# Two attention layers followed by top-2 mixture-of-experts routing over 4096 tokens

A Trainium2 kernel in raw Bass, and a series of changes to it. Each change is traced through the code, then its result is given.

The first layer handles eight batches of 512 tokens. It normalises each batch, projects queries, keys and values, runs masked attention in four head-group steps of eight units, and adds an int8-style feed-forward branch. Its batch body is unrolled into 32 slots, and the pool, scalar, vector and tensor engines each walk those slots while preparing batch `b + 2` beside the attention of batch `b`. Counting semaphores such as `dma_x`, `dve_xn`, `pe_xnT` and `act_xnT` order the shared buffers `xb`, `xn` and the PSUM tile `misc`; each wait names a cumulative count. The second layer computes attention and routing and scatters rows by expert, after which `experts` runs the gated expert products tile by tile and `combine` adds the two results per token.

## The inputs

The reference program's inputs, by name, type and shape:

~~~text
L0_attn_x: float32 [8, 512, 128]
L0_attn_w_in: float32 [384, 128]
L0_attn_b_in: float32 [384]
L0_attn_w_out: float32 [128, 128]
L0_attn_b_out: float32 [128]
L0_ffn_weight_q: int8 [128, 128]
L0_ffn_weight_scale: float32 [128]
L0_ffn_bias: float32 [128]
L1_attn_Wk: float32 [128, 128]
L1_attn_bk: float32 [128]
L1_attn_Wq: float32 [128, 128]
L1_attn_bq: float32 [128]
L1_attn_Wv: float32 [128, 128]
L1_attn_bv: float32 [128]
L1_ffn_norm_scale: float32 [128]
L1_ffn_w_router: float32 [8, 128]
L1_ffn_w_up: float32 [8, 512, 128]
L1_ffn_w_down: float32 [8, 128, 256]
~~~

## The kernel

This version passes the check below. Parts that the changes do not touch are left out, as marked.

~~~python
from contextlib import ExitStack
import concourse.bass as bass
from concourse import mybir
F32 = mybir.dt.float32
BF16 = mybir.dt.bfloat16
I32 = mybir.dt.int32
U32 = mybir.dt.uint32
ALU = mybir.AluOpType
ACT = mybir.ActivationFunctionType
AX = mybir.AxisListType
P = 128
NB = 8
T = 512
NT = T // P
H = 16
HD = P // H
HG = 4
STEPS = H // HG
UNITS = 2 * NT
SLOTS = STEPS * UNITS
MAGIC = 12582912.0
NEG = -1e30
ONE_PAIR = 1.0 + 16256 / 2 ** 23
QTERMS = (0, 0, 0, 1, 1, 2)
KTERMS = (0, 1, 2, 0, 1, 0)
NTERM = len(QTERMS)
MROW = NTERM * HD
QRUNS = ((0, 3, 0), (3, 2, 1), (5, 1, 2))
KRUNS = ((0, 3), (3, 2), (5, 1))
NLOAD = 2 * (len(QRUNS) + len(KRUNS) + 1)
# ... lines 31 to 33 left out
def piece_of(k):
    short, j = k % 2 == 0, k // 2
    return ((0, NT - 1) if short else (1, NT - 2))[j // HG], j % HG
def bank_of(step, n, banks):
    return banks[n % 2 if len(banks) == 2 else (2 * UNITS * step + n) % len(banks)]
def ahead(u, first):
    if first and u < UNITS // 2:
# ... lines 41 to 44 left out
def layer0(nc, ctx, x, w_inT, b_in, w_outT, b_out, wqT, wscale, fbias, x1_dram, buf, later):
    parts_dram = nc.dram_tensor("parts_dram", [NB + 1, 2, 3, P, T], BF16).ap()
    base_dram = nc.dram_tensor("base_dram", [NB + 1, P, NT, P], F32).ap()
    def sb(name, shape, dt=F32):
        return ctx.enter_context(nc.sbuf_tensor(name, shape, dt))
    def sem(name):
        return ctx.enter_context(nc.semaphore(name))
# ... lines 52 to 61 left out
    bsum_row = sb("bsum_row", [P, P])
    ident = buf["ident"]
    ident16 = sb("ident16", [P, P], BF16)
    mask = sb("mask", [P, 2, P], BF16)
    mask_lo, mask_hi = mask[:, 0, :], mask[:, 1, :]
    mhalf = sb("mhalf", [P, NT])
    xb = sb("xb", [P, NT, P])
    stats = sb("stats", [P, NT, 6])
    mv = sb("mv", [P, NT, 2])
# ... lines 71 to 99 left out
    ctxT = sb("ctxT", [P, T])
    x1s, dma_x1 = buf["x1s"], buf["x1_stored"]
    A = [ctx.enter_context(nc.psum_tensor(f"A{i}", [P, 512], F32)) for i in range(2)]
    SB = [ctx.enter_context(nc.psum_tensor(f"SB{i}", [P, 2, 512], F32)) for i in range(2)]
    PV = ctx.enter_context(nc.psum_tensor("PV", [P, 512], F32))
    misc = ctx.enter_context(nc.psum_tensor("misc", [P, 512], F32))
# ... lines 106 to 122 left out
    NCONST = 8
    MASKS = (1, 3, 5, 6)
    NMASK = MASKS[-1]
    def batches(eng, body):
        body(0, 0, True, False)
        with eng.Fori(0, (NB - 2) // 2) as i:
            body(2 * i + 1, 1, False, False)
            body(2 * i + 2, 0, False, False)
        body(NB - 1, 1, False, True)
    block = ctx.enter_context(nc.Block())
    @block.sync
    def _(sp):
        def wait(sem, value):
            sp.wait_ge(sem, value)
            if not isinstance(value, int):
                sp.sem_inc(sp_passed)
        xv = x.rearrange("b (i p) d -> b p i d", p=P)
        x1v = x1_dram.rearrange("b (i p) d -> b p i d", p=P)
        def load_x(g):
            sp.dma_start(xb[:], xv[g]).then_inc(dma_x, 16)
        def store_parts(g, which):
            tile, done, ready = ((qp, dma_pq, pool_q3), (kp, dma_pk, pool_k3))[which]
# ... lines 145 to 164 left out
        def place_max(step, hg, pg):
# ... lines 166 to 168 left out
            for par in range(2):
                r0 = 64 * par + MROW
                sp.dma_start(Qs[pg][r0:r0 + 2, 2 * hg:2 * hg + 2, :],
                             mT[4 * par:4 * par + 4, hg % 2, :]).then_inc(dma_m, 16)
        sp.dma_start(xb[:], xv[0]).then_inc(dma_x, 16)
        sp.dma_start(w_in[:], w_inT).then_inc(dma_w, 16)
        sp.dma_start(w_out[:], w_outT).then_inc(dma_w, 16)
# ... lines 176 to 198 left out
        def body(b, p, first, last):
            o = 1 - p
            if not last:
# ... lines 202 to 204 left out
                if not first:
                    wait(pe_B, SLOTS * b)
                load_q(b + 1, o)
            place_max(STEPS * b + 1, 1, p)
            if not last:
                load_k(b + 1, o)
            if not first:
                wait(dma_base_w, 16 * b)
                sp.dma_start(base_r[:], base_dram[b - 1]).then_inc(dma_base_r, 16)
            place_max(STEPS * b + 2, 2, p)
            if not first:
                wait(dve_x1, b)
                sp.dma_start(x1v[b - 1], x1s[:]).then_inc(dma_x1, 16)
            place_max(STEPS * b + 3, 3, p)
            if not last:
                store_parts(b + 2, 0)
                place_max(STEPS * b + 4, 0, o)
                store_parts(b + 2, 1)
                wait(pool_b2, b + 3)
                sp.dma_start(base_dram[b + 2], base2[:]).then_inc(dma_base_w, 16)
        batches(sp, body)
        wait(dma_x1, 16 * 2)
        for i in range(2):
            sp.dma_start(buf["xb"][i][:], x1v[i]).then_inc(dma_later, 16)
        for dst, src in later:
            sp.dma_start(dst[:], src).then_inc(dma_later, 16)
        wait(dve_x1, NB - 1)
        sp.dma_start(base_r[:], base_dram[NB - 1]).then_inc(dma_base_r, 16)
        wait(dve_x1, NB)
        sp.dma_start(x1v[NB - 1], x1s[:]).then_inc(dma_x1, 16)
        wait(dma_base_w, 16 * (NB + 1))
        wait(dma_stack, 16 * NLOAD * NB)
        wait(dma_later, 16 * (2 + len(later)))
    @block.gpsimd
    def _(pool):
        def wait(sem, value):
            pool.wait_ge(sem, value)
            if not isinstance(value, int):
                pool.sem_inc(pool_passed)
        pool.memset(ident[:], 0.0).then_inc(pool_const, 1)
        pool.memset(ident16[:], 0.0).then_inc(pool_const, 1)
        pool.memset(mask_lo, 0.0).then_inc(pool_const, 1)
        pool.memset(mask_hi, 0.0).then_inc(pool_const, 1)
        pool.memset(mhalf[:], -0.5).then_inc(pool_const, 1)
        wait(pool_const, 5)
        for m in (ident, ident16):
            pool.affine_select(out=m[:], in_=m[:], compare_op=ALU.not_equal, fill=1.0, base=0,
                               pattern=[[-1, P]], channel_multiplier=1).then_inc(pool_const, 1)
        pool.affine_select(out=mask_lo, in_=mask_lo, compare_op=ALU.is_ge, fill=NEG, base=0,
                           pattern=[[1, P]], channel_multiplier=-1).then_inc(pool_const, 1)
        pool.affine_select(out=mask_hi, in_=mask_hi, compare_op=ALU.is_ge, fill=NEG, base=0,
# ... lines 256 to 258 left out
        def fill_k(i):
            pool.memset(Ks[i][:].bitcast(F32), ONE_PAIR).then_inc(pool_fill, 1)
        fill_q(0)
        def rstd_of(g):
            wait(dve_ag, NT * (g + 1))
            pool.tensor_scalar(veps[:], mv[:, :, 1], 1e-5, None, ALU.add).then_inc(pool_ve, 1)
            wait(pool_ve, g + 1)
            pool.tensor_tensor(rstd[:], veps[:], mhalf[:], ALU.pow).then_inc(pool_rs, 1)
        def base_x(g):
            wait(dve_xn, NT * (g + 1))
            if not (isinstance(g, int) and g == 0):
                wait(pool_b1, g)
            pool.tensor_tensor(base0[:], xb[:], xn[:], ALU.add).then_inc(pool_b0, 1)
        def quant_scale(g):
            wait(dve_xr, g + 1)
# ... lines 274 to 304 left out
                wait(last, 16 * g)
            pool.tensor_tensor(tile[:, 2, :], r[:], tile[:, 1, :], ALU.subtract).then_inc(done, 1)
        def masks(b, hg, kt):
            wait(act_exp, SLOTS * b + UNITS * hg + 2 * kt + 2)
            if kt > 0:
                blk = Pb[:, kt, :, 0:P]
                pool.affine_select(out=blk, in_=blk, compare_op=ALU.is_ge, fill=0.0, base=0,
                                   pattern=[[0, HG], [1, P]], channel_multiplier=-1).then_inc(pool_mask, 1)
            if kt < NT - 1:
                w = window(kt)[1]
                blk = Pb[:, kt, :, w - P:w]
                pool.affine_select(out=blk, in_=blk, compare_op=ALU.is_ge, fill=0.0, base=0,
                                   pattern=[[0, HG], [-1, P]], channel_multiplier=1).then_inc(pool_mask, 1)
        rstd_of(0)
        base_x(0)
        fill_k(0)
        quant_scale(0)
        rest(0, 0)
        third(0, 0)
        rest(0, 1)
        rstd_of(1)
        third(0, 1)
        fill_k(1)
        quant_clip(0)
        quant_int(0)
        rest(1, 0)
        rest(1, 1)
        third(1, 0)
        third(1, 1)
        wait(dve_const, 2)
        base_bias(0)
        base_x(1)
        base_ffn(0)
        quant_scale(1)
        quant_clip(1)
        quant_int(1)
        fill_q(1)
        base_bias(1)
        base_ffn(1)
        def body(b, p, first, last):
            g = b + 2
            for u in range(SLOTS):
                if not last:
                    if u == 8:
                        rstd_of(g)
                    if u == 14:
                        base_x(g)
# ... lines 352 to 370 left out
        batches(pool, body)
        for dst, value in ((buf["tri"], 1.0), (buf["ones"], 1.0), (buf["mhalf"], -0.5)):
            pool.memset(dst[:], value).then_inc(pool_later, 1)
        wait(pool_later, 3)
        pool.affine_select(out=buf["tri"][:], in_=buf["tri"][:], compare_op=ALU.is_gt, fill=0.0, base=0,
                           pattern=[[1, P]], channel_multiplier=-1).then_inc(pool_later, 1)
    @block.scalar
    def _(act):
        act.wait_ge(dma_w, 16 * NCONST)
        SC = float(HD) ** -0.5
# ... lines 381 to 384 left out
        def evac_q(g):
            act.wait_ge(pe_q, g + 1)
            if isinstance(g, int) and g == 0:
                act.wait_ge(act_bq, 1)
            else:
                act.wait_ge(pool_rq, g)
                act.wait_ge(dma_pq, 16 * g)
# ... lines 392 to 412 left out
        def exp(b, u):
            hg, kt, half = u // UNITS, (u % UNITS) // 2, u % 2
            w = window(kt)[1]
            act.wait_ge(pe_B, SLOTS * b + u + 1)
            if not (isinstance(b, int) and b == 0 and hg == 0) and half == 0:
                act.wait_ge(pe_PV, NT * (STEPS * b + hg - 1) + kt + 1)
# ... lines 419 to 440 left out
        def body(b, p, first, last):
            for u in range(SLOTS):
                exp(b, u)
                if u % UNITS == 4 and not (first and u == 4):
                    evac_pv(STEPS * b + u // UNITS - 1, (u // UNITS - 1) % STEPS)
                if (u % UNITS == 2 if u >= UNITS or not first else u == 3) and not (last and u // UNITS == STEPS - 1):
                    evac_mT(STEPS * b + u // UNITS + 1, (u // UNITS + 1) % STEPS)
                if u == 12 and not first:
                    evac_ctxT(b - 1)
                if not last:
                    if u == 16:
                        evac_xnT(b + 2, p)
                    if u == 20:
                        evac_q(b + 2)
                    if u == 22:
                        evac_k(b + 2)
                    if u == 23:
                        second(b + 2, 0)
                    if u == 24:
                        evac_xqT(b + 2)
                    if u == 25:
                        second(b + 2, 1)
        batches(act, body)
        evac_pv(STEPS * NB - 1, STEPS - 1)
        evac_ctxT(NB - 1)
    @block.vector
    def _(dve):
        def bn(g, tiles):
            dve.wait_ge(dma_x, 16 * (g + 1))
            for i in tiles:
                nc.vector.bn_stats(stats[:, i, :], xb[:, i, :]).then_inc(dve_bn, 1)
        def ag(g):
            for i in range(NT):
                dve.wait_ge(dve_bn, NT * g + i + 1)
                if not isinstance(g, int):
                    dve.sem_inc(dve_passed)
                nc.vector.bn_aggr(mv[:, i, :], stats[:, i, :]).then_inc(dve_ag, 1)
        def norm(g, tiles):
            if 0 in tiles:
                dve.wait_ge(pool_rs, g + 1)
                if not (isinstance(g, int) and g == 0):
                    dve.wait_ge(pe_xnT, g)
                    dve.wait_ge(pool_t1, NT * g)
            for i in tiles:
                nc.vector.tensor_scalar(xn[:, i, :], xb[:, i, :], mv[:, i, 0:1], rstd[:, i:i + 1],
                                        ALU.subtract, ALU.mult).then_inc(dve_xn, 1)
        def absmax(g):
            dve.wait_ge(dve_xn, NT * (g + 1))
            nc.vector.tensor_reduce(amax[:], xn[:], AX.X, ALU.max, apply_absolute_value=True).then_inc(dve_amax, 1)
        def scales(g):
            dve.wait_ge(dve_amax, g + 1)
            if not (isinstance(g, int) and g == 0):
                dve.wait_ge(dve_ffn, NT * g)
            nc.vector.tensor_scalar(xscale[:], amax[:], 1e-6, 1.0 / 127.0, ALU.max, ALU.mult).then_inc(dve_xs, 1)
            dve.wait_ge(dve_xs, g + 1)
            nc.vector.reciprocal(xrec[:], xscale[:]).then_inc(dve_xr, 1)
        def ffn_out(g, tiles):
            if 0 in tiles:
                dve.wait_ge(pe_ffn, g + 1)
                if not (isinstance(g, int) and g == 0):
                    dve.wait_ge(pool_b2, g)
            for i in tiles:
                nc.vector.scalar_tensor_tensor(ffn[:, i, :], misc[:, i * P:(i + 1) * P], xscale[:, i:i + 1],
                                               ws_row[:], ALU.mult, ALU.mult).then_inc(dve_ffn, 1)
# ... lines 505 to 541 left out
        def clear_k(i):
            for par in range(2):
                heads = slice(H // 2, H) if par == 0 else slice(0, H // 2)
                nc.vector.memset(Ks[i][64 * par:64 * par + 64, heads, :].bitcast(F32), 0.0).then_inc(dve_fill, 1)
        bn(0, range(NT))
        ag(0)
        norm(0, range(NT))
        absmax(0)
        scales(0)
# ... lines 551 to 554 left out
        clear_k(0)
        bn(1, range(NT))
        ag(1)
        norm(1, range(NT))
        for va in Va:
            nc.vector.memset(va[:], 0.0).then_inc(dve_const, 1)
# ... lines 561 to 564 left out
        clear_k(1)
        ffn_out(0, range(NT))
        evac_v(0, 0)
        absmax(1)
# ... lines 569 to 572 left out
        for u in range(UNITS // 2):
            maxima(1, u, 1, early)
        ffn_out(1, range(NT))
        def body(b, p, first, last):
            for u in range(SLOTS):
                hg = u // UNITS
                step = STEPS * b + hg
                if u == 2 and first:
                    max_parts(1, 1)
                for n, v in ahead(u, first):
                    if not (last and hg + n >= STEPS):
                        maxima(step + n, v, (hg + n) % 2)
                if u % UNITS == 1 and not (first and hg == 0) and not (last and hg == STEPS - 1):
                    max_parts(step + 1, (hg + 1) % 2)
                if u == 3 and not last:
                    evac_v(b + 1, 1 - p)
                if u in (5, 7, 9, 11) and not first:
                    context(b - 1, (u - 5) // 2, misc)
                if u == 15 and not first:
                    out_x1(b - 1)
                if not last:
                    if u in (4, 6):
                        bn(b + 2, range(u - 4, u - 2))
                    if u == 7:
                        ag(b + 2)
                    if 10 <= u < 14:
                        norm(b + 2, [u - 10])
                    if u == 14:
                        absmax(b + 2)
                    if u == 15:
                        scales(b + 2)
                    if u >= SLOTS - NT:
                        ffn_out(b + 2, [u - (SLOTS - NT)])
            if not first:
                dve.wait_ge(dma_x1, 16 * b)
        batches(dve, body)
        for qb in range(NT):
            context(NB - 1, qb, (misc, A[0], A[1], PV)[qb])
        out_x1(NB - 1)
    @block.tensor
    def _(pe):
        def turn_xn(g, before):
            pe.wait_ge(dve_xn, NT * (g + 1))
            pe.wait_ge(*before)
            for i in range(NT):
                mm = nc.tensor.transpose(misc[:, i * P:(i + 1) * P], xn[:, i, :], ident[:])
            mm.then_inc(pe_xnT, 1)
        def project(g, pg, which, done, before):
            pe.wait_ge(act_xnT, g + 1)
            pe.wait_ge(*before)
            nc.tensor.matmul(misc[:], w_in[:, which * P:(which + 1) * P], xnT[pg][:], start=True, stop=True)\
# ... lines 624 to 644 left out
        def piece(step, n, hgs, pg, banks=A):
# ... lines 646 to 648 left out
            idx = 16 * step + n
            if not (isinstance(step, int) and idx < len(banks)):
                pe.wait_ge(dve_max, idx - len(banks) + 1)
            out = bank_of(step, n, banks)
            nc.tensor.matmul(out[:, 0:w], Qs[pg][:, h // 2, qb * P:(qb + 1) * P], Ks[pg][:, k_slot(h), lo:lo + w],
                             start=True, stop=True)
            if 0 < qb < NT - 1:
                ends, masks = out[:, 0:4 * P].rearrange("p (n w) -> p n w", w=2 * P)[:, :, 0:P], mask[:]
            else:
                ends, masks = (out[:, w - P:w], mask_hi) if qb == 0 else (out[:, 0:P], mask_lo)
            mm = nc.tensor.matmul(ends, ident16[:], masks, start=False, stop=True, skip_group_check=True)
            mm.then_inc(pe_A, 1)
# ... lines 661 to 666 left out
        def scores(b, u, p):
# ... lines 668 to 671 left out
            if not (isinstance(b, int) and b == 0 and u < 2):
                pe.wait_ge(act_exp, SLOTS * b + u - 1)
            else:
                pe.wait_ge(dve_max, 3 * UNITS - 2 + 2 * u)
            for j in range(2):
# ... lines 677 to 730 left out
        def body(b, p, first, last):
            o = 1 - p
            for u in range(SLOTS):
# ... lines 734 to 738 left out
                for k, unit in ahead(u, first):
                    if not (last and hg + k >= STEPS):
                        for n in (2 * unit, 2 * unit + 1):
                            piece(step + k, n, (hg + k) % STEPS, p if hg + k < STEPS else o)
                if u == 2 and not first:
                    turn_max(step + 1, 1, (dve_ffn, NT * ((b + 2) if not last else NB)))
                elif u == 3 and first:
                    turn_max(step + 1, 1, (dve_ffn, 2 * NT))
                elif u == 10:
                    turn_max(step + 1, 0, (dve_ctx, NT * (b - 1) + 3) if not first else (act_mT, step + 1))
                elif u == 18:
                    turn_max(step + 1, 1, (act_xnT, b + 3) if not last else (dve_x1, b))
                elif u == 26 and not last:
                    turn_max(step + 1, 0, (act_xqT, b + 3))
                if u == 3 and not last:
                    values(b + 1, o, (act_mT, STEPS * b + 2))
                if not first:
                    if u in (5, 7, 9, 11):
                        turn_ctx(b - 1, (u - 5) // 2, misc, {5: (dve_v, b + 2) if not last else (act_mT, STEPS * b + 2),
                                                       11: (act_mT, STEPS * b + 3)}
                                 .get(u, (dve_ctx, NT * (b - 1) + (u - 5) // 2)))
                    if u == 12:
                        turn_ctxn(b - 1, (act_mT, STEPS * b + 3))
                    if u == 14:
                        out_mm(b - 1)
                if not last:
                    if u == 16:
                        turn_xn(b + 2, (dve_x1, b) if not first else (act_mT, STEPS * b + 3))
                    if u == 20:
                        project(b + 2, p, 0, pe_q, (act_mT, STEPS * b + 4))
                    if u == 22:
                        project(b + 2, p, 1, pe_k, (act_q1, b + 3))
                    if u == 24:
                        turn_xq(b + 2, (act_k1, b + 3))
                    if u == 28:
                        ffn_mm(b + 2, (act_mT, STEPS * b + 5))
                if v in (1, 3) and not (first and hg == 0):
                    attend(step - 1, (hg - 1) % STEPS, NT - 2 + v // 2, p if hg else o)
                elif v in (5, 7):
                    attend(step, hg, (v - 5) // 2, p)
        batches(pe, body)
        attend(STEPS * NB - 1, STEPS - 1, NT - 2, 1)
        attend(STEPS * NB - 1, STEPS - 1, NT - 1, 1)
        for qb in range(NT):
            turn_ctx(NB - 1, qb, (misc, A[0], A[1], PV)[qb], (act_mT, STEPS * NB))
        turn_ctxn(NB - 1, (act_mT, STEPS * NB))
        out_mm(NB - 1)
NE = 8
HID = 256
TOPK = 2
TOKENS = NB * T
ROW = P + 2
CAP = TOKENS + P
NTILES = -(-(TOKENS * TOPK + NE * (P - 1)) // P // 8) * 8
def layer1_inputs(nc, ctx):
    def sb(name, shape, dt=F32):
        return ctx.enter_context(nc.sbuf_tensor("l1_" + name, shape, dt))
    buf = {n: sb(n, [P, P]) for n in ("wq", "wk", "wv", "bvr")}
    buf.update({n: sb(n, [P, 1]) for n in ("bqc", "bkc", "nsc")})
    buf["wr"] = sb("wr", [P, NE])
    buf["ident"] = sb("ident", [P, P])
    buf["tri"] = sb("tri", [P, P], BF16)
    buf["ones"] = sb("ones", [P, P], BF16)
    buf["mhalf"] = sb("mhalf", [P, NT])
    buf["xb"] = [sb(f"xb{i}", [P, NT, P]) for i in range(2)]
    buf["x1s"] = sb("x1s", [P, NT, P])
    buf["x1_stored"] = ctx.enter_context(nc.semaphore("x1_stored"))
    return buf
def layer1(nc, ctx, x1, buf, xs, x2b, tab, w_up, w_dn, w_up_in, w_dn_in):
    def sb(name, shape, dt=F32):
        return ctx.enter_context(nc.sbuf_tensor(name, shape, dt))
    def sem(name):
        return ctx.enter_context(nc.semaphore(name))
    wq, wk, wv, bvr, bqc, bkc, nsc, wr = (
        buf[n] for n in ("wq", "wk", "wv", "bvr", "bqc", "bkc", "nsc", "wr"))
    ident, tri, ones, mhalf, xb = (buf[n] for n in ("ident", "tri", "ones", "mhalf", "xb"))
    bqs = sb("l1_bqs", [P, 1])
    wrs = sb("l1_wrs", [P, NE])
# ... lines 817 to 855 left out
    M = [sb(f"M{i}", [P, NT, NE], BF16) for i in range(2)]
    S = [sb(f"S{i}", [P, NE], BF16) for i in range(2)]
# ... lines 858 to 878 left out
    Sb = [ctx.enter_context(nc.psum_tensor(f"l1_S{i}", [P, 512], F32)) for i in range(NT)]
    XV = ctx.enter_context(nc.psum_tensor("l1_XV", [P, 512], F32))
    QK = ctx.enter_context(nc.psum_tensor("l1_QK", [P, 512], F32))
    RT = ctx.enter_context(nc.psum_tensor("l1_RT", [P, 512], F32))
    OU = ctx.enter_context(nc.psum_tensor("l1_OU", [P, 512], F32))
    sp_passed, pool_passed, dve_passed = (sem("l1s_passed_" + n) for n in ("sp", "pool", "dve"))
    names = """x pad_hw const cdve ve rms_e inv base pay1 pay2 up sq xnT qT kT exp em bqs
        bn ag xn max v rec vs out ra rb fin
        p_xnT p_q p_k p_v p_r p_rank p_S p_out p_cnt sc_dma pad_dma""".split()
    s = {n: sem("l1s_" + n) for n in names}
# ... lines 889 to 892 left out
    dve_const, dve_bn, dve_ag, dve_xn, dve_max, dve_v, dve_rec, dve_vs, dve_out, dve_ra, dve_rb, dve_fin = (
        s[n] for n in "cdve bn ag xn max v rec vs out ra rb fin".split())
    pe_xnT, pe_q, pe_k, pe_v, pe_r, pe_rank, pe_S, pe_out, pe_cnt = (
        s[n] for n in "p_xnT p_q p_k p_v p_r p_rank p_S p_out p_cnt".split())
    dma_rows, dma_pads = [sem(f"l1s_rows{i}") for i in range(2)], s["pad_dma"]
    NCP = 5
    RA = 13
    RB = 11
    ISC = float(P) ** -0.5
    def batches(eng, body):
        body(0, 0, False, 0)
        with eng.Fori(0, (NB - 2) // 2) as i:
            body(2 * i + 1, 1, False, i + 1)
            body(2 * i + 2, 0, False, i + 1)
        body(NB - 1, 1, True, 0)
    block = ctx.enter_context(nc.Block())
    @block.sync
    def _(sp):
        def wait(sem, value):
            sp.wait_ge(sem, value)
            if not isinstance(value, int):
                sp.sem_inc(sp_passed)
        xv = x1.rearrange("b (i p) d -> b p i d", p=P)
        wait(buf["x1_stored"], 16 * NB)
        sp.dma_start(w_up[:], w_up_in).then_inc(dma_up, 16)
        sp.dma_start(w_dn[:], w_dn_in).then_inc(dma_dn, 16)
        wait(dve_const, 2)
        sp.dma_start(xs[NE * CAP:NE * CAP + P, :], padrow[:]).then_inc(dma_pad_hw, 16)
        def body(g, p, last, prior):
            if not last:
                wait(pool_base, g + 1)
                if not (isinstance(g, int) and g == 0):
                    wait(dma_x, 16 * g)
                sp.dma_start(xb[p][:], xv[(g + 2) % NB]).then_inc(dma_x, 16)
        batches(sp, body)
        wait(dma_pad_hw, 16)
        wait(dma_dn, 16)
        wait(dve_fin, 3)
        for e in range(NE):
            row = sp.value_load(padi[0:1, e:e + 1], min_val=0, max_val=NE * CAP - P)
            sp.dma_start(xs[bass.ds(row, P), :], padrow[:]).then_inc(dma_pads, 16)
        wait(dma_pads, 16 * NE)
    @block.gpsimd
    def _(pool):
        def wait(sem, value):
            pool.wait_ge(sem, value)
            if not isinstance(value, int):
                pool.sem_inc(pool_passed)
        def root_0():
            wait(dve_ag, NT)
            pool.tensor_scalar(arg[:, 0, :], mv[:, :, 1], 1e-5, None, ALU.add).then_inc(pool_ve, 1)
            wait(pool_ve, 1)
            pool.tensor_tensor(inv[1][:, 0, :], arg[:, 0, :], mhalf[:], ALU.pow).then_inc(pool_inv, 1)
        def roots(g, pg):
            wait(act_sq, NT * (g + 1))
            pool.tensor_scalar(arg[:, 1, :], ssq[:], 1.0 / P, 1e-6, ALU.mult, ALU.add).then_inc(pool_me, 1)
            wait(dve_ag, NT * (g + 2))
            pool.tensor_scalar(arg[:, 0, :], mv[:, :, 1], 1e-5, None, ALU.add).then_inc(pool_ve, 1)
            wait(pool_me, g + 1)
            wait(pool_ve, g + 2)
            pool.tensor_tensor(inv[pg][:], arg[:], mhalves[:], ALU.pow).then_inc(pool_inv, 1)
        def base_of(g, pg):
            wait(dve_xn, NT * (g + 1))
            if not (isinstance(g, int) and g < 2):
                wait(dve_out, g - 1)
            pool.tensor_tensor(base[pg][:], xb[pg][:], xn[pg][:], ALU.add).then_inc(pool_base, 1)
        def scatter(g, p):
            wait(dve_rb, RB * (g + 1))
            wait(act_pay2, g + 1)
            for i in range(NT):
                for k in range(TOPK):
                    pool.indirect_dma_start(
                        out=xs[:, :], out_offset=bass.IndirectOffsetOnAxis(ap=pos[p][:, i, k:k + 1], axis=0),
                        in_=pay[p][:, k, i, :], in_offset=None).then_inc(dma_rows[p], 16)
        root_0()
        pool.memset(mhalves[:], -0.5).then_inc(pool_const, 1)
        pool.iota(iota8i[:], [[1, NE]], base=0, channel_multiplier=0).then_inc(pool_const, 1)
        pool.iota(dest_i[:], [[TOPK * P, NT], [1, TOPK]], base=0, channel_multiplier=TOPK).then_inc(pool_const, 1)
        pool.iota(tile_i[:], [[1, NTILES]], base=0, channel_multiplier=0).then_inc(pool_const, 1)
        pool.iota(nine_i[:], [[1, NE + 1]], base=0, channel_multiplier=0).then_inc(pool_const, 1)
        wait(pool_const, NCP)
        roots(0, 0)
        base_of(0, 0)
        def body(g, p, last, prior):
            if not last:
                roots(g + 1, 1 - p)
                base_of(g + 1, 1 - p)
            scatter(g, p)
        batches(pool, body)
        for rows in dma_rows:
            wait(rows, 16 * TOPK * NT * NB // 2)
# ... lines 984 to 1042 left out
    def _(dve):
        def stat(g, pg):
# ... lines 1045 to 1048 left out
            for i in range(NT):
                nc.vector.bn_stats(stats[:, i, :], xb[pg][:, i, :]).then_inc(dve_bn, 1)
            for i in range(NT):
                dve.wait_ge(dve_bn, NT * g + i + 1)
# ... lines 1053 to 1055 left out
        def norm_of(g, pg):
# ... lines 1057 to 1059 left out
            for i in range(NT):
                nc.vector.tensor_scalar(xn[pg][:, i, :], xb[pg][:, i, :], mv[:, i, 0:1], inv[1 - pg][:, 0, i:i + 1],
                                        ALU.subtract, ALU.mult).then_inc(dve_xn, 1)
        def evac_v(g, pg):
# ... lines 1064 to 1088 left out
        def ranks(g, last):
# ... lines 1090 to 1094 left out
            nc.vector.tensor_tensor(Re[:], RT[:, 64:64 + NT * NE].rearrange("p (i e) -> p i e", e=NE),
                                    ebase[:].unsqueeze(1).to_broadcast([P, NT, NE]), ALU.add).then_inc(dve_rb, 1)
        def route_b(g, p):
            done = [RB * g]
            def step(ins, wait=True):
# ... lines 1100 to 1139 left out
        dve.wait_ge(dve_const, 10)
        route_a(0, 0)
        fin = [0]
        def step(ins, wait=True):
            ins.then_inc(dve_fin, 1)
            fin[0] += 1
            if wait:
                dve.wait_ge(dve_fin, fin[0])
        def rows_to_pad():
            dve.wait_ge(pe_cnt, 1)
            step(nc.vector.tensor_copy(cnt[:], RT[:, 128:128 + NE]))
            step(nc.vector.tensor_tensor(padp[:], cnt[0:1, :], ebase[0:1, :], ALU.add))
            step(nc.vector.tensor_copy(padi[:], padp[:]), False)
        def body(g, p, last, prior):
            o = 1 - p
            if last:
                ranks(g, last)
                rows_to_pad()
            for kt in range(NT):
                dve.wait_ge(pe_S, NT * g + kt + 1)
                dve.wait_ge(act_exp, NT * g)
                nc.vector.tensor_reduce(mneg[:, kt:kt + 1], Sb[kt][:], AX.X, ALU.max, negate=True)\
                    .then_inc(dve_max, 1)
            if not last:
                ranks(g, last)
                stat(g + 2, p)
            for kt in range(NT):
                dve.wait_ge(act_exp, NT * g + kt + 1)
                dve.wait_ge(pe_out, g)
                nc.vector.reciprocal(srec[:, kt:kt + 1], ssum[:, kt:kt + 1]).then_inc(dve_rec, 1)
                dve.wait_ge(dve_rec, NT * g + kt + 1)
                dve.wait_ge(dve_v, g + 1)
                nc.vector.tensor_scalar(vs[:, kt, :], v[p][:, kt, :], srec[:, kt:kt + 1], ISC, ALU.mult, ALU.mult)\
                    .then_inc(dve_vs, 1)
            route_b(g, p)
            if not last:
                evac_v(g + 1, o)
# ... lines 1177 to 1201 left out
    def _(pe):
# ... lines 1203 to 1249 left out
        def body(g, p, last, prior):
            o = 1 - p
            if last:
                rank(g, p, last)
            else:
                turn(g + 1, o)
            pe.wait_ge(act_k, g + 1)
# ... lines 1257 to 1275 left out
def experts(nc, ctx, xs, yk, w_up, w_dn, tab, ident):
    def sb(name, shape, dt=F32):
        return ctx.enter_context(nc.sbuf_tensor(name, shape, dt))
    def sem(name):
        return ctx.enter_context(nc.semaphore(name))
    R = 8
# ... lines 1282 to 1287 left out
    XT = [ctx.enter_context(nc.psum_tensor(f"XT{i}", [P, 512], F32)) for i in range(2)]
    UP = [ctx.enter_context(nc.psum_tensor(f"UP{i}", [P, 512], F32)) for i in range(2)]
    HT = [ctx.enter_context(nc.psum_tensor(f"HT{i}", [P, 512], F32)) for i in range(2)]
    DN = [ctx.enter_context(nc.psum_tensor(f"DN{i}", [P, 512], F32)) for i in range(2)]
# ... lines 1292 to 1295 left out
    dma_y = [sem(f"ex_y{i}") for i in range(R)]
    def tiles(eng, body):
        body(0, 0)
        with eng.Fori(1, NTILES // R - 1) as i:
# ... lines 1300 to 1307 left out
    def _(sp):
        def wait(sem, value):
            sp.wait_ge(sem, value)
            if not isinstance(value, int):
                sp.sem_inc(sp_passed)
        def load(t, r):
            row = sp.value_load(tab[0:1, 0, bass.ds(t, 1)], min_val=0, max_val=NE * CAP)
            sp.dma_start(xt[r][:], xs[bass.ds(row, P), :]).then_inc(dma_t[r], 16)
        for r in range(R):
            load(r, r)
        with sp.Fori(1, NTILES // R) as i:
            for r in range(R):
                wait(dma_y[r], 16 * i)
                load(R * i + r, r)
    @block.gpsimd
    def _(pool):
        def wait(sem, value):
            pool.wait_ge(sem, value)
            if not isinstance(value, int):
                pool.sem_inc(pool_passed)
        def body(t0, i):
            for r in range(R):
                wait(act_y, t0 + r + 1)
                pool.indirect_dma_start(
                    out=yk[:, :], out_offset=bass.IndirectOffsetOnAxis(ap=xt[r][:, P + 1:P + 2].bitcast(U32), axis=0),
                    in_=y[r][:], in_offset=None, bounds_check=TOKENS * TOPK - 1, oob_is_err=False)\
                    .then_inc(dma_y[r], 16)
        tiles(pool, body)
        for r in range(R):
            wait(dma_y[r], 16 * (NTILES // R))
    @block.scalar
    def _(act):
        def evac_xT(t, r):
            act.wait_ge(pe_xT, t + 1)
            act.activation(xT[r % 2][:], XT[r % 2][:, 0:P], ACT.Copy).then_inc(act_xT, 1)
        def evac_y(t, r):
            act.wait_ge(pe_dn, t + 1)
            act.activation(y[r][:], DN[r % 2][:, 0:P], ACT.Copy).then_inc(act_y, 1)
        act.activation(sg[0][:, 0:1], ident[:, 0:1], ACT.Silu).then_inc(act_table, 1)
        act.wait_ge(act_table, 1)
        evac_xT(0, 0)
        def body(t0, i):
            for r in range(R):
                t = t0 + r
                if lag(t0, 0, R):
                    act.wait_ge(dma_y[r], 16 * i)
                if more(t0, r):
                    evac_xT(t + 1, (r + 1) % R)
                act.wait_ge(pe_up, t + 1)
                if lag(t0, r, 2):
                    act.wait_ge(dve_h, t - 1)
                act.activation(sg[r % 2][:], UP[r % 2][:, HID:2 * HID], ACT.Silu).then_inc(act_silu, 1)
                if lag(t0, r, 2):
                    evac_y(t - 2, (r - 2) % R)
        tiles(act, body)
        for t in (NTILES - 2, NTILES - 1):
            evac_y(t, t % R)
    @block.vector
    def _(dve):
        def turned(t, r):
            dve.wait_ge(pe_hT, t + 1)
            nc.vector.tensor_copy(hT[r % 2][:], HT[r % 2][:, 0:HID]).then_inc(dve_hT, 1)
        def body(t0, i):
            for r in range(R):
                t = t0 + r
                if lag(t0, r, 1):
                    turned(t - 1, r - 1)
                dve.wait_ge(act_silu, t + 1)
                nc.vector.scalar_tensor_tensor(h[r % 2][:], sg[r % 2][:], xt[r][:, P:P + 1], UP[r % 2][:, 0:HID],
                                               ALU.mult, ALU.mult).then_inc(dve_h, 1)
        tiles(dve, body)
        turned(NTILES - 1, NTILES - 1)
    @block.tensor
    def _(pe):
        def turn(t, r, before):
            pe.wait_ge(dma_t[r], 16 * before)
            nc.tensor.transpose(XT[r % 2][:, 0:P], xt[r][:, 0:P], ident[:]).then_inc(pe_xT, 1)
        def expert_of(t):
            return pe.value_load(tab[0:1, 1, bass.ds(t, 1)], min_val=0, max_val=NE - 1)
        def turn_h(t, r, some):
            pe.wait_ge(dve_h, t + 1)
            if some:
                pe.wait_ge(dve_hT, t - 1)
            for j in range(2):
                mm = nc.tensor.transpose(HT[r % 2][:, j * P:(j + 1) * P], h[r % 2][:, j * P:(j + 1) * P], ident[:])
            mm.then_inc(pe_hT, 1)
        def down(t, r, some, e):
            pe.wait_ge(dve_hT, t + 1)
            if some:
                pe.wait_ge(act_y, t - 1)
            for j in range(2):
                mm = nc.tensor.matmul(DN[r % 2][:, 0:P], hT[r % 2][:, j * P:(j + 1) * P],
                                      w_dn[:, bass.ds(e * 2 + j, 1), :].rearrange("p a d -> p (a d)"),
                                      start=j == 0, stop=j == 1)
            mm.then_inc(pe_dn, 1)
        turn(0, 0, 1)
        kept = {n: pe.alloc_register(name) for n, name in ((-2, "last_but_one"), (-1, "last"), (0, "first"))}
        def expert_kept(n):
            return pe.snap(kept[n], min_val=0, max_val=NE - 1)
        pe.reg_load(kept[0], tab[0:1, 1, 0:1])
        def body(t0, i):
            experts_of = {n: expert_kept(n) for n in kept if lag(t0, n, 0)}
            for r in range(R):
                t = t0 + r
                pe.wait_ge(act_xT, t + 1)
                if lag(t0, r, 2):
                    pe.wait_ge(dve_h, t - 1)
                nc.tensor.matmul(UP[r % 2][:], xT[r % 2][:],
                                 w_up[:, bass.ds(experts_of[r], 1), :].rearrange("p a d -> p (a d)"),
                                 start=True, stop=True).then_inc(pe_up, 1)
                if r < R - 1:
                    experts_of[r + 1] = expert_of(t + 1)
                elif more(t0, r):
                    pe.reg_load(kept[0], tab[0:1, 1, bass.ds(t + 1, 1)])
                if more(t0, r):
                    turn(t + 1, (r + 1) % R, i + 1 if r < R - 1 else i + 2)
                if lag(t0, r, 1):
                    turn_h(t - 1, (r - 1) % R, lag(t0, r, 3))
                if lag(t0, r, 2):
                    down(t - 2, (r - 2) % R, lag(t0, r, 4), experts_of[r - 2])
            for n in (-2, -1):
                pe.reg_mov(kept[n], experts_of[R + n])
        tiles(pe, body)
        turn_h(NTILES - 1, NTILES - 1, True)
        for t in (NTILES - 2, NTILES - 1):
            down(t, t, True, expert_kept(t - NTILES))
def combine(nc, ctx, yk, x2b, out):
    yb = ctx.enter_context(nc.sbuf_tensor("yb", [P, NB, NT, TOPK, P], F32))
    ysum = ctx.enter_context(nc.sbuf_tensor("ysum", [P, NB, NT, P], F32))
    res = ctx.enter_context(nc.sbuf_tensor("res", [P, NB, NT, P], F32))
    loaded = [ctx.enter_context(nc.semaphore(f"cb_load{b}")) for b in range(NB)]
    added, done, stored = (ctx.enter_context(nc.semaphore("cb_" + n)) for n in ("added", "done", "stored"))
# ... lines 1440 to 1443 left out
    def _(sp):
        for b in range(NB):
            sp.dma_start(yb[:, b].rearrange("p i k d -> p i (k d)"), yv[b]).then_inc(loaded[b], 16)
    @block.vector
    def _(dve):
        for b in range(NB):
            dve.wait_ge(loaded[b], 16)
            nc.vector.tensor_tensor(ysum[:, b], yb[:, b, :, 0, :], yb[:, b, :, 1, :], ALU.add).then_inc(added, 1)
            dve.wait_ge(added, b + 1)
            nc.vector.tensor_tensor(res[:, b], ysum[:, b], x2b[:, b * NT:(b + 1) * NT, :], ALU.add).then_inc(done, 1)
    @block.scalar
    def _(act):
        for b in range(NB):
            act.wait_ge(done, b + 1)
            act.dma_start(ov[b], res[:, b]).then_inc(stored, 16)
        act.wait_ge(stored, 16 * NB)
def build(nc, x, w_inT, b_in, w_outT, b_out, wqT, wscale, fbias, WqT, bq, WkT, bk, WvT, bv, nscale, wrT,
          w_up_in, w_dn_in, out):
    x1 = nc.dram_tensor("x1_dram", [NB, T, P], F32).ap()
    xs = nc.dram_tensor("expert_rows", [NE * CAP + P, ROW], F32).ap()
    yk = nc.dram_tensor("results", [TOKENS * TOPK, P], F32).ap()
    with ExitStack() as outer:
        def sb(name, shape, dt=F32):
            return outer.enter_context(nc.sbuf_tensor(name, shape, dt))
        buf = layer1_inputs(nc, outer)
        column = {"bqc": bq, "bkc": bk, "nsc": nscale}
        later = [(buf[n], src) for n, src in (("wq", WqT), ("wk", WkT), ("wv", WvT), ("wr", wrT))]
        later += [(buf[n], column[n].rearrange("(p a) -> p a", a=1)) for n in column]
        later += [(buf[n], src.partition_broadcast(P)) for n, src in (("bvr", bv),)]
        with ExitStack() as ctx:
            layer0(nc, ctx, x, w_inT, b_in, w_outT, b_out, wqT, wscale, fbias, x1, buf, later)
# ... lines 1475 to 1488 left out
def kernel(**inputs):
# ... lines 1490 to 1505 left out
    args = [nc.dram_tensor(k, v.shape, mybir.dt.from_np(v.dtype), kind="ExternalInput").ap()
            for k, v in arrays.items()]
    args.append(nc.dram_tensor("out", [NB, T, P], F32, kind="ExternalOutput").ap())
# ... lines 1509 to 1512 left out
~~~

## The check

Each version is built for the chip and then run in the instruction-level simulator with its race detector on. The run must end, and the outputs must be finite and agree with the reference within bounds. A version can fail by a data race (a PSUM bank conflict among them), a semaphore race, a deadlock, NaN or inf, wrong values, a read of memory that it has not written, or a refusal by the build. The simulator fills memory that was never written with NaN and refuses most reads of bytes that still belong to an earlier tile.

## Change 1, to the kernel above

~~~diff
--- before.py
+++ after.py
@@ -466,7 +466,8 @@
     @block.vector
     def _(dve):
         def bn(g, tiles):
-            dve.wait_ge(dma_x, 16 * (g + 1))
+            if 0 in tiles:
+                dve.wait_ge(dma_x, 16 * (g + 1))
             for i in tiles:
                 nc.vector.bn_stats(stats[:, i, :], xb[:, i, :]).then_inc(dve_bn, 1)
         def ag(g):
@@ -591,18 +592,15 @@
                 if u == 15 and not first:
                     out_x1(b - 1)
                 if not last:
-                    if u in (4, 6):
-                        bn(b + 2, range(u - 4, u - 2))
+                    bn(b + 2, {5: (0, 1), 7: (2, 3)}.get(u, ()))
                     if u == 7:
                         ag(b + 2)
-                    if 10 <= u < 14:
-                        norm(b + 2, [u - 10])
+                    norm(b + 2, {10: (0,), 11: (1,), 12: (2,), 13: (3,)}.get(u, ()))
                     if u == 14:
                         absmax(b + 2)
                     if u == 15:
                         scales(b + 2)
-                    if u >= SLOTS - NT:
-                        ffn_out(b + 2, [u - (SLOTS - NT)])
+                    ffn_out(b + 2, {28: (0,), 29: (1,), 30: (2,), 31: (3,)}.get(u, ()))
             if not first:
                 dve.wait_ge(dma_x1, 16 * b)
         batches(dve, body)
~~~

`bn` waits on `dma_x` only when tile 0 is among its tiles, its calls move from slots 4 and 6 to 5 and 7, and table lookups replace the slot conditions of `bn`, `norm` and `ffn_out`. Two things are to be checked: whether the `dma_x` wait before tile 0 covers all reads of `xb`, and whether calls with an empty tuple issue neither a wait nor an instruction.

All four tiles of `xb` arrive by one transfer, `sp.dma_start(xb[:], xv[g]).then_inc(dma_x, 16)`, and `bn` awaits `16 * (g + 1)`. The Trainium skill's page "DMA: Bandwidth & Descriptors" says that the full 16 means all data has landed. For `b = 0` the wait is 48, met in slot 5 ahead of tiles 0 and 1. Slot 7 reads tiles 2 and 3 behind it on the same in-order queue; a second wait for 48 on a rising count would pass at once. `norm` reads `xb` in slots 10 to 13, later still, so slot 7 does not lengthen the use of `xb`. `ag` follows `bn` inside slot 7 and awaits `dve_bn` 9 to 12: eight increments from the prologue plus four.

With `()`, `0 in tiles` is false and `for i in tiles` makes no trip in `bn`, `norm` and `ffn_out`, so neither a wait nor an instruction is emitted. The keys 10 to 13 and 28 to 31 give tiles 0 to 3, and 28 equals `SLOTS - NT`. `dve_xn` and `dve_ffn` therefore still rise by four per batch.

Verdict: it passes the check.

Result: the version passed the check.

## Change 2, to the kernel above

~~~diff
--- before.py
+++ after.py
@@ -466,7 +466,8 @@
     @block.vector
     def _(dve):
         def bn(g, tiles):
-            dve.wait_ge(dma_x, 16 * (g + 1))
+            if 0 in tiles:
+                dve.wait_ge(dma_x, 16 * (g + 1))
             for i in tiles:
                 nc.vector.bn_stats(stats[:, i, :], xb[:, i, :]).then_inc(dve_bn, 1)
         def ag(g):
@@ -601,8 +602,7 @@
                         absmax(b + 2)
                     if u == 15:
                         scales(b + 2)
-                    if u >= SLOTS - NT:
-                        ffn_out(b + 2, [u - (SLOTS - NT)])
+                    ffn_out(b + 2, {28: (0,), 29: (1,), 30: (2,), 31: (3,)}.get(u, ()))
             if not first:
                 dve.wait_ge(dma_x1, 16 * b)
         batches(dve, body)
~~~

`bn` waits on `dma_x` only when tile 0 is among its tiles, and the batch body selects the tile of `ffn_out` by a table lookup in every slot. Two things are to be checked: whether the wait made for tiles 0 and 1 of `xb` also covers tiles 2 and 3 in slot 6, and whether `ffn_out` with an empty tuple leaves `dve_ffn` and all waits untouched.

In the batch body `bn(b + 2, range(u - 4, u - 2))` gets `range(0, 2)` in slot 4 and `range(2, 4)` in slot 6. Only the first contains 0, so slot 4 waits for `dma_x` at `16 * (b + 3)` and slot 6 does not. One transfer fills the whole of `xb[:]` and adds 16, so that count stands for tiles 2 and 3 as much as for 0 and 1. The vector queue is strict FIFO, as the Trainium skill's page "PSUM — Partial Sum Buffer" states; slot 6 thus comes behind the satisfied wait, and the count never falls. The prologue calls pass `range(NT)`, which contains 0.

The `ffn_out` lookup returns `()` for `u` from 0 to 27. There `if 0 in tiles` fails and the loop makes no trip: no `pe_ffn` wait, no `pool_b2` wait, no increment. Slot 28 passes `(0,)`, so both waits precede its read of `misc` and write of `ffn`; slots 29 to 31 pass tiles 1 to 3. Four `dve_ffn` increments per batch remain, which is what `scales` counts with `NT * g`.

Verdict: it passes the check.

Result: the version passed the check.

## Change 3, to the kernel above

~~~diff
--- before.py
+++ after.py
@@ -762,7 +762,7 @@
                     if u == 14:
                         out_mm(b - 1)
                 if not last:
-                    if u == 16:
+                    if u == 18:
                         turn_xn(b + 2, (dve_x1, b) if not first else (act_mT, STEPS * b + 3))
                     if u == 20:
                         project(b + 2, p, 0, pe_q, (act_mT, STEPS * b + 4))
~~~

The tensor engine's call of `turn_xn(b + 2, ...)` in the batch body moves from slot 16 to slot 18. Two things are to be checked: whether the `act_xnT` count of `b + 3` that `turn_max` awaits in slot 18 can be reached from instructions issued before it, and whether `evac_xnT` in the scalar engine's slot 16 can get `pe_xnT` without holding back an `exp` that the tensor engine needs first.

In the tensor engine's slot 18, `turn_max(step + 1, 1, (act_xnT, b + 3) if not last else (dve_x1, b))` stands in the `elif` chain above `turn_xn(b + 2, ...)`. Take `b = 0`: the awaited count is 3. `project` awaits `act_xnT` at `g + 1`, so batches 0 and 1 account for 2, and the third increment belongs to `evac_xnT(2, p)`. That call copies out what `turn_xn(2)` writes to `misc`, so it needs the third `pe_xnT`, which `mm.then_inc(pe_xnT, 1)` gives once per `turn_xn`. `turn_xn(2)` is now behind `turn_max` on the same engine, whose matmuls, transposes included, run in program order by the Trainium skill's page "TensorE: Matmul & The Clock Gate".

On the scalar engine, slot 16 issues `exp(b, 16)` and then `evac_xnT(b + 2, p)`, which stops with `pe_xnT` at 2 of 3. `exp(b, 17)` is behind it, so `act_exp` stays at 17, while `scores` for unit 19 would need 18.

The `turn_max` wait already closes the circle: tensor waits for `act_xnT`, scalar waits for `pe_xnT`, and its producer is queued behind the tensor engine's wait. Both engines halt in the first batch.

Verdict: it deadlocks.

Result: the version deadlocked.

~~~text
DeadlockException: Deadlock detected!
simulate(): machine quiescent with 31 timeline(s) still parked — deadlock:
  core 0 I-1084: parked on SemWait { wait: SyncWait { sync_type: semaphore, id: 157, ant_name: Some("pe_xnT"), wait_mode: sem_ge_imm, wait_value: Some(3), wait_reg: None }, receive_overhead_ns: 8 }
  core 0 I-1086: parked on DeviceAcquire { device: Engine { engine: Activation, component: WAIT_STAGE }, role: OTHER, parts: DeviceParts { mask: 65535, mode: 0 } }
  core 0 I-1088: parked on DeviceAcquire { device: Engine { engine: Activation, component: WAIT_STAGE }, role: OTHER, parts: DeviceParts { mask: 65535, mode: 0 } }
  core 0 I-127: parked on SemWait { wait: SyncWait { sync_type: semaphore, id: 155, ant_name: Some("act_mT"), wait_mode: sem_ge_imm, wait_value: Some(4), wait_reg: None }, receive_overhead_ns: 0 }
[cut]
~~~
